# Revision of buffer-ring depth and of mark, semaphore and helper names in the hand-scheduled two-block attention kernel

A Trainium2 kernel in raw Bass, reviewed for correctness before it was run.

## The reference

~~~python
import numpy as np
import jax
import jax.numpy as jnp
def _softmax(x, axis=-1):
    return jax.nn.softmax(x, axis=axis)
def _gelu(x):
    return jax.nn.gelu(x, approximate=True)
def _silu(x):
    return jax.nn.silu(x)
def _sigmoid(x):
    return jax.nn.sigmoid(x)
def _layernorm(x, axis=-1, eps=1e-05):
    m = jnp.mean(x, axis=axis, keepdims=True)
    v = jnp.var(x, axis=axis, keepdims=True)
    return (x - m) / jnp.sqrt(v + eps)
def _scatter_add(tgt, idx, src, axis=0):
    return tgt.at[idx].add(src)
def _segment_sum(src, seg, n):
    return jax.ops.segment_sum(src, seg, n)
kernel_name = 'mk_pixart_seq_d2_seqx_r4_a295e5'
def setup_inputs(seed: int=0):
    np.random.seed(seed)
    _w = jnp.asarray
    def _rec_inputs():
        import jax
        import jax.numpy as jnp
        _rk = jax.random.key(seed)
        x = 7.22e-05 + 1 * jax.random.normal(jax.random.fold_in(_rk, 1), (16, 256, 256), jnp.float32)
        _lenS = 256 - jax.random.randint(jax.random.fold_in(_rk, 7), (16,), 0, max(1, 256 // 4) + 1, jnp.int32)
        _lenS2 = 256 - jax.random.randint(jax.random.fold_in(_rk, 8), (16,), 0, max(1, 256 // 4) + 1, jnp.int32)
        cond_1024 = 0.000887014 + 1.03683 * jax.random.normal(jax.random.fold_in(_rk, 11), (16, 256), jnp.float32)
        _ctx_1024P = jax.random.normal(jax.random.fold_in(_rk, 12), (16, 16, 256), jnp.float32)
        _ctx_1024c = jax.random.dirichlet(jax.random.fold_in(_rk, 512), 0.3 * jnp.ones((16,), jnp.float32), (16, 256))
        _ctx_1024t = jnp.einsum('bsk,bkd->bsd', _ctx_1024c, _ctx_1024P)
        _ctx_1024t = _ctx_1024t * jax.lax.rsqrt(jnp.mean(jnp.square(_ctx_1024t)) + 1e-12) * 0.953939
        ctx_1024 = 0.00086875 + 0.999764 * (_ctx_1024t + 0.3 * jax.random.normal(jax.random.fold_in(_rk, 612), (16, 256, 256), jnp.float32))
        return (x, cond_1024, ctx_1024)
    x, cond_1024, ctx_1024 = _rec_inputs()
    def _L0_xcond_setup():
        import jax, jax.numpy as jnp
        import numpy as np
        C = 256
        H = 16
        D = C // H
        WIN = 128
        SHIFT = 64
        TOPK = 16
        HID = 1024
        EPS = 1e-06
        def _ln(x):
            x32 = x.astype(jnp.float32)
            m = x32.mean(-1, keepdims=True)
            v = jnp.mean((x32 - m) ** 2, axis=-1, keepdims=True)
            return ((x32 - m) * jax.lax.rsqrt(v + EPS)).astype(x.dtype)
        def _self_attn(h, w_qkv, b_qkv, w_so, b_so):
            B, L, _ = h.shape
            qkv = h @ w_qkv + b_qkv
            qkv = jnp.roll(qkv, -SHIFT, axis=1)
            nw = L // WIN
            qkv = qkv.reshape(B, nw, WIN, 3, H, D)
            q, k, v = (qkv[:, :, :, 0], qkv[:, :, :, 1], qkv[:, :, :, 2])
            scores = jnp.einsum('bnqhd,bnkhd->bnhqk', q, k) / jnp.sqrt(jnp.float32(D)).astype(h.dtype)
            attn = jax.nn.softmax(scores, axis=-1)
            o = jnp.einsum('bnhqk,bnkhd->bnqhd', attn, v).reshape(B, L, C)
            o = jnp.roll(o, SHIFT, axis=1)
            return o @ w_so + b_so
        def _topk_cross_attn(h, ctx, w_q, b_q, w_kv, b_kv, w_co, b_co):
            B, L, _ = h.shape
            Lc = ctx.shape[1]
            q = (h @ w_q + b_q).reshape(B, L, H, D)
            kv = (ctx @ w_kv + b_kv).reshape(B, Lc, 2, H, D)
            k, v = (kv[:, :, 0], kv[:, :, 1])
            scores = jnp.einsum('bqhd,bkhd->bhqk', q, k) / jnp.sqrt(jnp.float32(D)).astype(h.dtype)
            top_s, top_i = jax.lax.top_k(scores, TOPK)
            attn = jax.nn.softmax(top_s, axis=-1)
            v_bh = jnp.transpose(v, (0, 2, 1, 3))
            vg = jnp.take_along_axis(v_bh[:, :, None, :, :], top_i[..., None], axis=3)
            o = jnp.einsum('bhqk,bhqkd->bqhd', attn, vg).reshape(B, L, C)
            return o @ w_co + b_co
        def _swiglu(h, w_m1, b_m1, w_m2, b_m2):
            u = h @ w_m1 + b_m1
            a, b = (u[..., :HID], u[..., HID:])
            return jax.nn.silu(a) * b @ w_m2 + b_m2
        key = jax.random.key(seed)
        ks = jax.random.split(key, 24)
        s = 0.02
        inp = {'x': jax.random.normal(ks[0], (2, 1024, C), jnp.float32), 'mod': jax.random.normal(ks[1], (2, C), jnp.float32), 'context': jax.random.normal(ks[2], (2, 256, C), jnp.float32), 'w_ada': jax.random.normal(ks[3], (C, 9 * C), jnp.float32) * s, 'b_ada': jnp.zeros((9 * C,), jnp.float32), 'w_qkv': jax.random.normal(ks[4], (C, 3 * C), jnp.float32) * s, 'b_qkv': jnp.zeros((3 * C,), jnp.float32), 'w_so': jax.random.normal(ks[5], (C, C), jnp.float32) * s, 'b_so': jnp.zeros((C,), jnp.float32), 'w_q': jax.random.normal(ks[6], (C, C), jnp.float32) * s, 'b_q': jnp.zeros((C,), jnp.float32), 'w_kv': jax.random.normal(ks[7], (C, 2 * C), jnp.float32) * s, 'b_kv': jnp.zeros((2 * C,), jnp.float32), 'w_co': jax.random.normal(ks[8], (C, C), jnp.float32) * s, 'b_co': jnp.zeros((C,), jnp.float32), 'w_m1': jax.random.normal(ks[9], (C, 2 * HID), jnp.float32) * s, 'b_m1': jnp.zeros((2 * HID,), jnp.float32), 'w_m2': jax.random.normal(ks[10], (HID, C), jnp.float32) * s, 'b_m2': jnp.zeros((C,), jnp.float32)}
        return inp
    _L0_xcond_all = _L0_xcond_setup()
    _L0_xcond_in = {k: v for k, v in _L0_xcond_all.items() if k in ('w_ada', 'b_ada', 'w_qkv', 'b_qkv', 'w_so', 'b_so', 'w_q', 'b_q', 'w_kv', 'b_kv', 'w_co', 'b_co', 'w_m1', 'b_m1', 'w_m2', 'b_m2')}
    del _L0_xcond_all
    def _L1_xcond_setup():
        import jax, jax.numpy as jnp
        import numpy as np
        EPS = 1e-05
        def _ada_ln(x, c, W_ss, b_ss):
            mu = jnp.mean(x, axis=-1, keepdims=True)
            var = jnp.mean((x - mu) ** 2, axis=-1, keepdims=True)
            h = (x - mu) / jnp.sqrt(var + EPS)
            ss = jax.nn.silu(c) @ W_ss + b_ss
            scale, bias = jnp.split(ss, 2, axis=-1)
            return (1.0 + scale)[:, None, :] * h + bias[:, None, :]
        key = jax.random.key(seed)
        ks = jax.random.split(key, 12)
        B, Lq, Lkv, H = (8, 512, 128, 256)
        s = 0.02
        return {'x_q': jax.random.normal(ks[0], (B, Lq, H), jnp.float32), 'x_kv': jax.random.normal(ks[1], (B, Lkv, H), jnp.float32), 't_vec': jax.random.normal(ks[2], (B, H), jnp.float32), 'Wq': jax.random.normal(ks[3], (H, H), jnp.float32) * s, 'bq': jnp.zeros((H,), jnp.float32), 'Wkv': jax.random.normal(ks[4], (H, 2 * H), jnp.float32) * s, 'bkv': jnp.zeros((2 * H,), jnp.float32), 'Wp': jax.random.normal(ks[5], (H, H), jnp.float32) * s, 'bp': jnp.zeros((H,), jnp.float32), 'Wss_q': jax.random.normal(ks[6], (H, 2 * H), jnp.float32) * s, 'bss_q': jnp.zeros((2 * H,), jnp.float32), 'Wss_kv': jax.random.normal(ks[7], (H, 2 * H), jnp.float32) * s, 'bss_kv': jnp.zeros((2 * H,), jnp.float32)}
    _L1_xcond_all = _L1_xcond_setup()
    _L1_xcond_in = {k: v for k, v in _L1_xcond_all.items() if k in ('Wq', 'bq', 'Wkv', 'bkv', 'Wp', 'bp', 'Wss_q', 'bss_q', 'Wss_kv', 'bss_kv')}
    del _L1_xcond_all
    return {'x': x, 'cond_1024': cond_1024, 'ctx_1024': ctx_1024, 'L0_xcond_w_ada': _L0_xcond_in['w_ada'], 'L0_xcond_b_ada': _L0_xcond_in['b_ada'], 'L0_xcond_w_qkv': _L0_xcond_in['w_qkv'], 'L0_xcond_b_qkv': _L0_xcond_in['b_qkv'], 'L0_xcond_w_so': _L0_xcond_in['w_so'], 'L0_xcond_b_so': _L0_xcond_in['b_so'], 'L0_xcond_w_q': _L0_xcond_in['w_q'], 'L0_xcond_b_q': _L0_xcond_in['b_q'], 'L0_xcond_w_kv': _L0_xcond_in['w_kv'], 'L0_xcond_b_kv': _L0_xcond_in['b_kv'], 'L0_xcond_w_co': _L0_xcond_in['w_co'], 'L0_xcond_b_co': _L0_xcond_in['b_co'], 'L0_xcond_w_m1': _L0_xcond_in['w_m1'], 'L0_xcond_b_m1': _L0_xcond_in['b_m1'], 'L0_xcond_w_m2': _L0_xcond_in['w_m2'], 'L0_xcond_b_m2': _L0_xcond_in['b_m2'], 'L1_xcond_Wq': _L1_xcond_in['Wq'], 'L1_xcond_bq': _L1_xcond_in['bq'], 'L1_xcond_Wkv': _L1_xcond_in['Wkv'], 'L1_xcond_bkv': _L1_xcond_in['bkv'], 'L1_xcond_Wp': _L1_xcond_in['Wp'], 'L1_xcond_bp': _L1_xcond_in['bp'], 'L1_xcond_Wss_q': _L1_xcond_in['Wss_q'], 'L1_xcond_bss_q': _L1_xcond_in['bss_q'], 'L1_xcond_Wss_kv': _L1_xcond_in['Wss_kv'], 'L1_xcond_bss_kv': _L1_xcond_in['bss_kv']}
def reference(x, cond_1024, ctx_1024, L0_xcond_w_ada, L0_xcond_b_ada, L0_xcond_w_qkv, L0_xcond_b_qkv, L0_xcond_w_so, L0_xcond_b_so, L0_xcond_w_q, L0_xcond_b_q, L0_xcond_w_kv, L0_xcond_b_kv, L0_xcond_w_co, L0_xcond_b_co, L0_xcond_w_m1, L0_xcond_b_m1, L0_xcond_w_m2, L0_xcond_b_m2, L1_xcond_Wq, L1_xcond_bq, L1_xcond_Wkv, L1_xcond_bkv, L1_xcond_Wp, L1_xcond_bp, L1_xcond_Wss_q, L1_xcond_bss_q, L1_xcond_Wss_kv, L1_xcond_bss_kv):
    import jax
    import jax.numpy as jnp
    def _L0_xcond_ref(x, mod, context, w_ada, b_ada, w_qkv, b_qkv, w_so, b_so, w_q, b_q, w_kv, b_kv, w_co, b_co, w_m1, b_m1, w_m2, b_m2):
        import jax, jax.numpy as jnp
        import numpy as np
        C = 256
        H = 16
        D = C // H
        WIN = 128
        SHIFT = 64
        TOPK = 16
        HID = 1024
        EPS = 1e-06
        def _ln(x):
            x32 = x.astype(jnp.float32)
            m = x32.mean(-1, keepdims=True)
            v = jnp.mean((x32 - m) ** 2, axis=-1, keepdims=True)
            return ((x32 - m) * jax.lax.rsqrt(v + EPS)).astype(x.dtype)
        def _self_attn(h, w_qkv, b_qkv, w_so, b_so):
            B, L, _ = h.shape
            qkv = h @ w_qkv + b_qkv
            qkv = jnp.roll(qkv, -SHIFT, axis=1)
            nw = L // WIN
            qkv = qkv.reshape(B, nw, WIN, 3, H, D)
            q, k, v = (qkv[:, :, :, 0], qkv[:, :, :, 1], qkv[:, :, :, 2])
            scores = jnp.einsum('bnqhd,bnkhd->bnhqk', q, k) / jnp.sqrt(jnp.float32(D)).astype(h.dtype)
            attn = jax.nn.softmax(scores, axis=-1)
            o = jnp.einsum('bnhqk,bnkhd->bnqhd', attn, v).reshape(B, L, C)
            o = jnp.roll(o, SHIFT, axis=1)
            return o @ w_so + b_so
        def _topk_cross_attn(h, ctx, w_q, b_q, w_kv, b_kv, w_co, b_co):
            B, L, _ = h.shape
            Lc = ctx.shape[1]
            q = (h @ w_q + b_q).reshape(B, L, H, D)
            kv = (ctx @ w_kv + b_kv).reshape(B, Lc, 2, H, D)
            k, v = (kv[:, :, 0], kv[:, :, 1])
            scores = jnp.einsum('bqhd,bkhd->bhqk', q, k) / jnp.sqrt(jnp.float32(D)).astype(h.dtype)
            top_s, top_i = jax.lax.top_k(scores, TOPK)
            attn = jax.nn.softmax(top_s, axis=-1)
            v_bh = jnp.transpose(v, (0, 2, 1, 3))
            vg = jnp.take_along_axis(v_bh[:, :, None, :, :], top_i[..., None], axis=3)
            o = jnp.einsum('bhqk,bhqkd->bqhd', attn, vg).reshape(B, L, C)
            return o @ w_co + b_co
        def _swiglu(h, w_m1, b_m1, w_m2, b_m2):
            u = h @ w_m1 + b_m1
            a, b = (u[..., :HID], u[..., HID:])
            return jax.nn.silu(a) * b @ w_m2 + b_m2
        m = jax.nn.silu(mod) @ w_ada + b_ada
        sh_msa, sc_msa, g_msa, sh_mca, sc_mca, g_mca, sh_mlp, sc_mlp, g_mlp = [m[:, i * C:(i + 1) * C][:, None, :] for i in range(9)]
        h = _ln(x) * (1 + sc_msa) + sh_msa
        h = _self_attn(h, w_qkv, b_qkv, w_so, b_so)
        x = x + h * g_msa
        h = _ln(x) * (1 + sc_mca) + sh_mca
        h = _topk_cross_attn(h, context, w_q, b_q, w_kv, b_kv, w_co, b_co)
        x = x + h * g_mca
        h = _ln(x) * (1 + sc_mlp) + sh_mlp
        h = _swiglu(h, w_m1, b_m1, w_m2, b_m2)
        x = x + h * g_mlp
        return x
    def _L1_xcond_ref(x_q, x_kv, t_vec, Wq, bq, Wkv, bkv, Wp, bp, Wss_q, bss_q, Wss_kv, bss_kv):
        import jax, jax.numpy as jnp
        import numpy as np
        EPS = 1e-05
        def _ada_ln(x, c, W_ss, b_ss):
            mu = jnp.mean(x, axis=-1, keepdims=True)
            var = jnp.mean((x - mu) ** 2, axis=-1, keepdims=True)
            h = (x - mu) / jnp.sqrt(var + EPS)
            ss = jax.nn.silu(c) @ W_ss + b_ss
            scale, bias = jnp.split(ss, 2, axis=-1)
            return (1.0 + scale)[:, None, :] * h + bias[:, None, :]
        B, Lq, H = x_q.shape
        Lkv = x_kv.shape[1]
        nh = 16
        dh = H // nh
        xq = _ada_ln(x_q, t_vec, Wss_q, bss_q)
        xkv = _ada_ln(x_kv, t_vec, Wss_kv, bss_kv)
        q = (xq @ Wq + bq).reshape(B, Lq, nh, dh)
        kv = (xkv @ Wkv + bkv).reshape(B, Lkv, 2, nh, dh)
        k = kv[:, :, 0]
        v = kv[:, :, 1]
        scores = jnp.einsum('bqhd,bkhd->bhqk', q, k) / jnp.sqrt(jnp.float32(dh))
        attn = jax.nn.softmax(scores, axis=-1)
        out = jnp.einsum('bhqk,bkhd->bqhd', attn, v).reshape(B, Lq, H)
        return x_q + (out @ Wp + bp)
    x = _L0_xcond_ref(x, cond_1024, ctx_1024, L0_xcond_w_ada, L0_xcond_b_ada, L0_xcond_w_qkv, L0_xcond_b_qkv, L0_xcond_w_so, L0_xcond_b_so, L0_xcond_w_q, L0_xcond_b_q, L0_xcond_w_kv, L0_xcond_b_kv, L0_xcond_w_co, L0_xcond_b_co, L0_xcond_w_m1, L0_xcond_b_m1, L0_xcond_w_m2, L0_xcond_b_m2)
    x = _L1_xcond_ref(x, ctx_1024, cond_1024, L1_xcond_Wq, L1_xcond_bq, L1_xcond_Wkv, L1_xcond_bkv, L1_xcond_Wp, L1_xcond_bp, L1_xcond_Wss_q, L1_xcond_bss_q, L1_xcond_Wss_kv, L1_xcond_bss_kv)
    return x
_drawn_inputs = setup_inputs
def setup_inputs(seed=0):
    import zlib
    import numpy as np
    out = dict(_drawn_inputs(seed))
    spreads = {'L0_xcond_b_ada': (0.0, 0.389),
     'L0_xcond_b_qkv': (0.0, 0.8),
     'L0_xcond_b_so': (0.0, 0.37),
     'L0_xcond_b_q': (0.0, 0.8),
     'L0_xcond_b_kv': (0.0, 0.8),
     'L0_xcond_b_co': (0.0, 0.409),
     'L0_xcond_b_m1': (0.0, 0.8),
     'L0_xcond_b_m2': (0.0, 1.388),
     'L1_xcond_bq': (0.0, 2.0),
     'L1_xcond_bkv': (0.0, 0.8),
     'L1_xcond_bp': (0.0, 0.631),
     'L1_xcond_bss_q': (0.0, 2.0),
     'L1_xcond_bss_kv': (0.0, 2.0)}
    factors = {'L0_xcond_w_qkv': 8.0,
     'L0_xcond_w_so': 6.081,
     'L0_xcond_w_q': 5.125,
     'L0_xcond_w_kv': 3.439,
     'L0_xcond_w_co': 3.212,
     'L0_xcond_w_m1': 6.137,
     'L0_xcond_w_m2': 6.121,
     'L1_xcond_Wq': 57.86,
     'L1_xcond_Wss_q': 64.0,
     'L1_xcond_Wkv': 3.855,
     'L1_xcond_Wp': 3.72,
     'L1_xcond_Wss_kv': 8.0}
    for name, (base, spread) in spreads.items():
        noise = np.random.default_rng([zlib.crc32(name.encode()), seed]).standard_normal(out[name].shape)
        drawn = base * np.exp(spread * noise) if base else spread * noise
        out[name] = jnp.asarray(drawn.astype(out[name].dtype))
    for name, factor in factors.items():
        out[name] = (out[name] * factor).astype(out[name].dtype)
    return out
~~~

## The kernel before

This version passed the check below.

Parts that the change does not touch are left out, as marked.

~~~python
from contextlib import ExitStack
import concourse.bass as bass
import concourse.mybir as mybir
F32 = mybir.dt.float32
F16 = mybir.dt.float16
BF16 = mybir.dt.bfloat16
ALU = mybir.AluOpType
ACT = mybir.ActivationFunctionType
AX = mybir.AxisListType
P = 128
SLOT = 32
FAR = 2.0 ** 100
class Program:
    TAIL = {"sp": 2000.0, "pe": 315.0, "act": 269.0, "dve": 242.0, "pool": 190.0}
    def __init__(self, nc, ctx):
        self.nc, self.ctx = nc, ctx
        self.queue = {"sp": [], "pe": [], "act": [], "dve": [], "pool": []}
        self.waited = {e: {} for e in self.queue}
        self.count, self.sems, self.marks = {}, {}, {}
        self.clock = {e: 0.0 for e in self.queue}
        self.busy = {e: 0.0 for e in self.queue}
        self.done = {}
# ... lines 23 to 25 left out
    def sem(self, name):
        if name not in self.sems:
            self.sems[name] = self.ctx.enter_context(self.nc.semaphore(name))
# ... lines 29 to 43 left out
    def wait(self, engine, *marks):
        for mark in marks:
            name, value = mark
            self.clock[engine] = max(self.clock[engine], self.done[mark])
            if self.waited[engine].get(name, 0) >= value:
                continue
            self.waited[engine][name] = value
# ... lines 51 to 68 left out
def build(nc, A, out):
    B, L, C = A["x"].shape
    H = 16
    D = C // H
    TOP = 16
    SHIFT = 64
    HID = A["L0_xcond_w_m2"].shape[0]
    CC = C // P
    LT = L // P
    HC = HID // P
    G4 = P // SLOT
    NG = H // G4
    assert (CC, LT, NG, D) == (2, 2, 4, 16) and TOP == 16 and SHIFT * 2 == P
    QSCALE = float(D) ** -0.5
    with ExitStack() as ctx:
        prog = Program(nc, ctx)
        op, wait = prog.op, prog.wait
        def sb(name, shape, dt):
            return ctx.enter_context(nc.sbuf_tensor(name, shape, dt))
        def ring(name, n, shape, dt):
            return Ring([sb(f"{name}{i}", shape, dt) for i in range(n)], prog.done)
        def psum(name, n):
            return Ring([ctx.enter_context(nc.psum_tensor(f"{name}{i}", [P, 512], F32)) for i in range(n)], prog.done)
# ... lines 92 to 96 left out
        NB = {"ada": 18, "qkv": 6, "so": 2, "q": 2, "kv": 4, "co": 2, "m1": 16, "m2": 2,
# ... lines 98 to 107 left out
        NBR = rows
# ... lines 109 to 111 left out
        W = {}
        for name, src, k, n, scale in (
            ("qkv", "L0_xcond_w_qkv", CC, 3 * C, 1.0), ("so", "L0_xcond_w_so", CC, C, 1.0),
            ("q", "L0_xcond_w_q", CC, C, QSCALE), ("kv", "L0_xcond_w_kv", CC, 2 * C, 1.0),
            ("co", "L0_xcond_w_co", CC, C, 1.0), ("m1", "L0_xcond_w_m1", CC, 2 * HID, 1.0),
            ("m2", "L0_xcond_w_m2", HC, C, 1.0), ("Wq", "L1_xcond_Wq", CC, C, QSCALE),
            ("Wkv", "L1_xcond_Wkv", CC, 2 * C, 1.0), ("Wp", "L1_xcond_Wp", CC, C, 1.0),
        ):
            W[name] = dict(src=A[src].rearrange("(k p) n -> p k n", p=P), k=k, n=n, scale=scale,
                           hi=sb(f"w_{name}_hi", [P, k, n], F16), lo=sb(f"w_{name}_lo", [P, k, n], F16))
        NA = NB["ada"]
        cond_T = sb("cond_T", [P, CC, B], F32)
# ... lines 124 to 138 left out
        self_parts = ring("self_parts", 2, [P, 2, CC, L], F16)
        top_parts = ring("top_parts", 1, [P, 2, CC, L], F16)
        last_k_parts = ring("last_k_parts", 1, [P, 2, CC, L], F16)
        last_q_parts = ring("last_q_parts", 1, [P, 2, CC, L], F16)
        values = {kind: ring(f"v_{kind}", n, [P, LT, H, SLOT], F32) for kind, n in
                  (("soft", 3), ("top", 2))}
        tanh_ring = ring("tanh", 2, [P, 2, L], F32)
        gated_ring = ring("gated", 2, [P, 2, L], F32)
        hid_ring = ring("hid", 1, [P, 2, HC, L], F16)
        prob_ring = ring("prob", 4, [P, 512], F32)
        osum_ring = ring("osum", 3, [P, NG, L], F32)
        recip_ring = ring("recip", 4, [P, H], F32)
        rest_ring = ring("rest", 4, [P, L], F32)
        best_ring = ring("best", 4, [P, LT, 8], F32)
        far_ring = ring("far", 10, [P, LT, L], BF16)
        rowmax_ring = ring("rowmax", 3, [P, 8, LT, 8], F32)
        guard_ring = ring("guard", 3, [16, P], F16)
        NR = 3 * D
        PARTS = {"q": (0, 1, 0), "k": (0, 0, 1)}
        stacks, slots = {}, []
        for pair_of in (("top0", "top1"), ("soft0", "soft1")):
            halves = {w: sb(f"{w}_stack_{pair_of[0]}_{pair_of[1]}", [P, H, L], F16) for w in "qk"}
            for name, base in zip(pair_of, (0, P // 2)):
                slots.append(dict(
                    name=name, tile=halves, base=base,
                    q=halves["q"][base:base + NR + 1, :, :], k=halves["k"][base:base + NR + 1, :, :],
                    dq=nc.dram_tensor(f"dq_{name}", (2, C, L), F16, kind="Internal").ap(),
                    dk=nc.dram_tensor(f"dk_{name}", (2, C, L), F16, kind="Internal").ap(),
                    dm=nc.dram_tensor(f"dm_{name}", (H, LT, P), F16, kind="Internal").ap()))
# ... lines 168 to 175 left out
        def mm(o, lhsT, rhs, start, stop, signal=None):
            n = cols(rhs)
            ns = (0.43 if lhsT.dtype == F16 and n == L else 0.7) * n
            return op("pe", lambda e: e.matmul(o, lhsT, rhs, start=start, stop=stop), signal,
                      ns=128.0 * n / L if n >= P and lhsT.free_size() == SLOT else max(27.0, ns))
        def turn(o, i, signal=None):
            n = i.partition_size()
# ... lines 183 to 186 left out
        def dma(o, i, signal):
            return op("sp", lambda e: e.dma_start(o, i), signal, 16, ns=60.0, after=600.0)
        def dve(o, emit, signal=None, n=None):
            return op("dve", emit, signal, ns=((n or cols(o)) + 66) / 0.96)
# ... lines 191 to 204 left out
        def pool_tt(o, a, b, f, signal=None):
            per = 165.0 if f == ALU.pow else 1.95
            return op("pool", lambda e: e.tensor_tensor(o, a, b, f), signal, ns=150 + per * cols(o))
        def pool_ts(o, a, s1, s2, f0, f1, signal=None):
            return op("pool", lambda e: e.tensor_scalar(o, a, s1, s2, f0, f1), signal,
                      ns=(300 if cols(o) == L else 160) + cols(o) / 1.2)
        def prologue():
            marks = prog.marks
            z = op("pool", lambda e: e.memset(ident32[:, :], 0.0), "const")
            z = op("pool", lambda e: e.memset(ident16[:, :], 0.0), "const")
            wait("pool", z)
            for t in (ident32, ident16):
                one = op("pool", lambda e, t=t: e.affine_select(
                    out=t[:, :], in_=t[:, :], compare_op=ALU.not_equal, fill=1.0, base=0,
                    pattern=[[-1, P]], channel_multiplier=1), "const")
            marks["const"] = one
            op("dve", lambda e: e.memset(minus_half[:, :], -0.5), "const_dve")
            for kind in stacks:
                for s in stacks[kind].tiles:
                    lo = s["base"] + SLOT
                    op("dve", lambda e, s=s, lo=lo: e.memset(s["tile"]["k"][lo:lo + SLOT, :, :], 1.0), "const_dve")
            for v in [v for r in values.values() for v in r.tiles]:
                marks["const2"] = op("dve", lambda e, v=v: e.memset(v[:, :, :, D:SLOT], 1.0), "const_dve")
            for name, src in bias_src.items():
                at = bias_at[name]
                m = dma(bias_rows[at:at + NB[name], :], A[src].rearrange("(m p) -> m p", p=P), "small_in")
            m = dma(cond, A["cond_1024"], "small_in")
            wait("pe", marks["const"], m)
            i, bank, _ = bank_any.take()
            turn(bank[:, 0:NBR], bias_rows)
            for c in range(CC):
                t = turn(bank[:, 128 + B * c:128 + B * (c + 1)], cond[:, c * P:(c + 1) * P], "pe_pre")
# ... lines 237 to 255 left out
            turn_no = [0]
            def staged(src, k, n):
                i = turn_no[0] % 2
                turn_no[0] += 1
                wait("sp", *stage_free[i])
                view = stage[i][:, 0:k * n].rearrange("p (k n) -> p k n", k=k)
                return i, view, dma(view, src, f"stage_in{i}")
            def modulation(dst, src, bias, m0, n):
                si, view, landed = staged(
                    A[src].rearrange("(k p) n -> p k n", p=P)[:, :, m0 * P:(m0 + n) * P], CC, n * P)
                i, bank, free = bank_any.take()
                wait("pe", landed, marks["cond"], *free)
                for m in range(n):
                    for c in range(CC):
# ... lines 270 to 340 left out
        def held(*rings):
            while not all(r.ready() for r in rings):
                yield
            at = max(min(r.free_at[i] for i in r.idle) for r in rings)
# ... lines 345 to 353 left out
        def together(*steps):
# ... lines 355 to 358 left out
            for g in steps:
                prog.parts.append([prog.now, run(g), False])
            while left[0]:
                yield
        def modulated(name):
            while name not in prog.marks:
                yield
            yield from due(prog.marks[name])
            wait("act", prog.marks[name], prog.marks["bias"])
        def split_in(w):
            while "mark" not in w:
                yield
        def layer_norm(src, src_marks, scale, shift, eps, result):
            yield from due(*src_marks)
            yield from held(stats_ring, mv_ring, rstd_ring, norm_ring)
            si, stats, sfree = stats_ring.take()
            mi, mv, mfree = mv_ring.take()
            ri, rstd, rfree = rstd_ring.take()
            ni, norm, nfree = norm_ring.take()
            wait("dve", *src_marks, *sfree, *mfree)
            for t in range(LT):
                m = dve(None, lambda e, t=t: e.bn_stats(stats[:, t, :], src[:, t, :]), "dve_ln", C)
            yield
            wait("dve", m)
            for t in range(LT):
                m = dve(None, lambda e, t=t: e.bn_aggr(mv[:, t, :], stats[:, t, :]), "dve_ln", 26)
            stats_ring.release(si, m)
            yield
            wait("pool", m, prog.marks["const2"], *rfree, *nfree)
            m = pool_ts(rstd[:, 0, :], mv[:, :, 1], eps, 1.0, ALU.add, ALU.mult, "pool_ln")
            wait("pool", m)
            m = pool_tt(rstd[:, 1, :], rstd[:, 0, :], minus_half[:, :], ALU.pow, "pool_ln")
            wait("pool", m)
            m = pool_tt(rstd[:, 0, :], mv[:, :, 0], rstd[:, 1, :], ALU.mult, "pool_ln")
            wait("pool", m)
            m = pool_ts(rstd[:, 2, :], rstd[:, 0, :], -1.0, 0.0, ALU.mult, ALU.add, "pool_ln")
            mv_ring.release(mi, m)
            wait("pool", m)
            for t in range(LT):
                m = pool_ts(norm[:, t, :], src[:, t, :], rstd[:, 1, t:t + 1], rstd[:, 2, t:t + 1],
                            ALU.mult, ALU.add, "pool_ln")
            rstd_ring.release(ri, m)
# ... lines 401 to 403 left out
            yield from bank_to_split(result)
            bi, bank, bfree = bank_any.take()
            wait("pe", m, *bfree)
            for c in range(CC):
                for t in range(LT):
# ... lines 409 to 415 left out
        def split(bi, bank, mark, affine, result):
# ... lines 417 to 430 left out
            yield
            wait("pool", m)
            m2 = pool_tt(pair[:, 1, :, :], full[:, :, :], pair[:, 0, :, :], ALU.subtract, "pool_split")
            full_ring.release(fi, m2)
            result.update(pair=pair, index=pi, marks=[m, m2])
            yield
        def project(bank_at, w, cols, pair, chunks, signal):
            for k in range(chunks):
                for n, (a, b) in enumerate((("hi", 0), ("hi", 1), ("lo", 0))):
                    last = k == chunks - 1 and n == 2
                    m = mm(bank_at, w[a][:, k, cols], pair[:, b, k, :], k == 0 and n == 0, last,
                           signal if last else None)
            return m
        def to_stack(slot, which, res):
            s, name, d = slot[which], slot["name"] + which, slot["d" + which]
            wait("sp", prog.marks["const2"], *res["marks"], *slot.get("free_d" + which, []))
            for part in range(2):
                m = dma(d[part].rearrange("(c p) l -> p c l", p=P), res["pair"][:, part, :, :], f"to_{name}")
            res["ring"].release(res["index"], m)
            wait("sp", m, *slot.get("free", []))
            for r, part in enumerate(PARTS[which]):
                m = dma(s[r * D:(r + 1) * D, :, :], d[part].rearrange("(h d) l -> d h l", d=D), f"from_{name}")
            slot["free_d" + which] = [m]
            slot[which + "_mark"] = m
        def project_values(w, col0, h, ring, v):
            yield from split_in(w)
            yield from held(bank_any, ring)
            bi, bank, bfree = bank_any.take()
            v["ring"] = ring
            v["index"], v["tile"], vfree = ring.take()
            pair = h["pair"]
            wait("pe", *h["marks"], w["mark"], prog.marks["const2"], *bfree)
            for t in range(LT):
                o = bank[:, t * C:(t + 1) * C]
                for k in range(CC):
                    for n, (a, b) in enumerate(((0, "hi"), (1, "hi"), (0, "lo"))):
                        last = k == CC - 1 and n == 2
                        m = mm(o, pair[:, a, k, t * P:(t + 1) * P], w[b][:, k, col0:col0 + C],
                               k == 0 and n == 0, last,
                               "pe_v" if last and t == LT - 1 else None)
            h["reads"] = h.get("reads", []) + [m]
            yield
            wait("act", m, *vfree)
            v["mark"] = act(v["tile"][:, :, :, 0:D].rearrange("p t h d -> p (t h) d"),
                            bank[:, :].rearrange("p (g d) -> p g d", d=D), ACT.Copy, "act_v")
            bank_any.release(bi, v["mark"])
        def project_parts(w, col0, bias, h, pairs, res):
            yield from split_in(w)
            yield from bank_to_split(res, pairs)
            bi, bank, bfree = bank_any.take()
            wait("pe", *h["marks"], w["mark"], *bfree)
            for c in range(CC):
                m = project(bank[:, c * L:(c + 1) * L], w, slice(col0 + c * P, col0 + (c + 1) * P), h["pair"], CC,
                            "pe_qk")
            h["reads"] = h.get("reads", []) + [m]
            yield from split(bi, bank, m, [(None, bias(c)) for c in range(CC)], res)
        def query_bias(j):
            return lambda c: q_bias[:, CC * j + c:CC * j + c + 1]
        def bias_at_chunk(at):
            return lambda c: bias_col[:, at + c:at + c + 1]
        def guard(slot, rm, h0, n, mark, done):
            yield from held(bank_any, guard_ring)
            bi, bank, bfree = bank_any.take()
            gi, g, gfree = guard_ring.take()
            wait("pe", mark, *bfree)
            m = turn(bank[0:n * LT, 0:P], rm[:, 0:n, :, 0].rearrange("p h t -> p (h t)"), "pe_turn")
            yield
            wait("act", m, *gfree)
            m = act(g[0:n * LT, :], bank[0:n * LT, 0:P], ACT.Copy, "act_guard", scale=-1.0)
            bank_any.release(bi, m)
            name = slot["name"]
            wait("sp", m, *slot.get(("free_dm", h0), []))
            m = dma(slot["dm"][h0:h0 + n].rearrange("h t l -> (h t) l"), g[0:n * LT, :], f"to_m{name}_{h0}")
            guard_ring.release(gi, m)
            wait("sp", m, *slot.get("free", []))
            m = dma(slot["q"][NR:NR + 1, h0:h0 + n, :],
                    slot["dm"][h0:h0 + n].rearrange("(o h) t l -> o h (t l)", o=1), f"from_m{name}_{h0}")
            slot["free_dm", h0] = [m]
            done["mark"] = m
            yield
        def attend_group(slot, osum, g, window, far, marks):
            q, k, v = slot["q"], slot["k"], slot["v"]["tile"]
            step = 2 if window else 1
            todo = []
            yield from held(bank_out)
            out_bank = bank_out.take()
            for h0 in range(g * G4, (g + 1) * G4, step):
                yield from held(bank_any, prob_ring)
                bi, bank, bfree = bank_any.take()
                pi, prob, pfree = prob_ring.take()
                wait("pe", slot["v"]["mark"], slot["q_mark"], slot["k_mark"], prog.marks["const2"], *marks, *bfree)
                for h in range(h0, h0 + step):
                    for t in range(LT):
                        if window:
                            at = ((h - h0) * LT + t) * P
                            m = mm(bank[:, at:at + P], k[:, h, t * P:(t + 1) * P], q[:, h, t * P:(t + 1) * P],
                                   True, True, "pe_prob")
                            continue
                        o = bank[:, t * L:(t + 1) * L]
                        m = mm(o, k[:, h, t * P:(t + 1) * P], q[:, h, :], True, far is None,
                               "pe_prob" if far is None else None)
                        if far is not None:
                            fi, ftile, fmark = far[h % G4]
                            wait("pe", fmark)
                            for j in range(LT):
                                m = mm(o[:, j * P:(j + 1) * P], ftile[:, j, t * P:(t + 1) * P], ident16[:, :],
                                       False, j == LT - 1, "pe_prob" if j == LT - 1 else None)
                if far is not None:
                    far_ring.release(far[h0 % G4][0], m)
                wait("act", m, *pfree)
                e = act(prob[:, :], bank[:, :], ACT.Exp, "act_exp")
                bank_any.release(bi, e)
                todo.append((h0, pi, prob, e))
                yield
                if len(todo) == 2:
                    values_of(*todo.pop(0), window, step, g, out_bank, v)
            while todo:
                m = values_of(*todo.pop(0), window, step, g, out_bank, v)
                if todo:
                    yield
            oi, obank, _ = out_bank
            wait("act", m, *osum["free"])
            osum["mark"] = act(osum["tile"][:, g, :], obank[:, 0:L], ACT.Copy, "act_osum")
            bank_out.release(oi, osum["mark"])
            return m
        def values_of(h0, pi, prob, e, window, step, g, out_bank, v):
            _, obank, ofree = out_bank
            wait("pe", e, *ofree)
            for h in range(h0, h0 + step):
                j = (h - g * G4) * SLOT
# ... lines 561 to 569 left out
        def row_maxima(slot, window, h8, done):
# ... lines 571 to 574 left out
            step = 2 if window else 1
            for h0 in range(h8, h8 + 8, step):
                yield from held(bank_any)
                bi, bank, bfree = bank_any.take()
                wait("pe", slot["q_mark"], slot["k_mark"], *bfree)
                for h in range(h0, h0 + step):
                    for t in range(LT):
                        if window:
                            at = ((h - h0) * LT + t) * P
                            m = mm(bank[:, at:at + P], q[0:NR, h, t * P:(t + 1) * P],
                                   k[0:NR, h, t * P:(t + 1) * P], True, True, "pe_score")
                        else:
                            m = mm(bank[:, t * L:(t + 1) * L], q[0:NR, h, t * P:(t + 1) * P], k[0:NR, h, :],
                                   True, True, "pe_score")
                yield from due(m)
                wait("dve", m, *rfree)
                m = dve_rowmax(rm[:, h0 - h8:h0 - h8 + step, :, 0],
                               bank[:, :].rearrange("p (h t k) -> p h t k", h=step, t=LT), "dve_max")
                bank_any.release(bi, m)
# ... lines 594 to 599 left out
            done = {}
            yield from together(*[row_maxima(slot, window, h8, done) for h8 in range(0, H, 8)])
            for g in range(NG):
                yield from due(done[g * G4 // 8 * 8])
                m = yield from attend_group(slot, osum, g, window, None, [done[g * G4 // 8 * 8]])
                yield
            slot["free"] = [m]
            slot["v"]["ring"].release(slot["v"]["index"], m)
        def finish_attention(osum, value_bias, w, scale, shift, X, result):
            yield from split_in(w)
            yield from due(osum["mark"])
            yield from held(norm_ring)
            ni, norm, nfree = norm_ring.take()
            for t in range(LT):
                yield from held(bank_any, recip_ring)
                bi, bank, bfree = bank_any.take()
                ri, rc, rfree = recip_ring.take()
                wait("pe", osum["mark"], *bfree)
                for g in range(NG):
                    m = turn(bank[:, g * P:(g + 1) * P], osum["tile"][:, g, t * P:(t + 1) * P],
                             "pe_turn" if g == NG - 1 else None)
                yield
                heads = bank[:, :].rearrange("p (h s) -> p h s", s=SLOT)
                wait("dve", m, *rfree, *nfree)
                m2 = dve_reciprocal(rc[:, :], heads[:, :, D], "dve_norm")
                yield
                wait("dve", m2)
                m2 = dve_tt(norm[:, t, :].rearrange("p (h d) -> p h d", d=D), heads[:, :, 0:D],
                            rc[:, :].unsqueeze(2).broadcast_to([P, H, D]), ALU.mult, "dve_norm")
                bank_any.release(bi, m2)
                recip_ring.release(ri, m2)
            osum_ring.release(osum["index"], m)
            yield
            res = {}
            yield from bank_to_split(res)
            bi, bank, bfree = bank_any.take()
            wait("pe", m2, *bfree)
            for c in range(CC):
                for t in range(LT):
                    m = turn(bank[:, c * L + t * P:c * L + (t + 1) * P], norm[:, t, c * P:(c + 1) * P],
                             "pe_turn" if (c, t) == (CC - 1, LT - 1) else None)
            norm_ring.release(ni, m)
            yield from split(bi, bank, m, [(None, value_bias(c)) for c in range(CC)], res)
            yield from held(bank_any)
            bi, bank, bfree = bank_any.take()
            wait("pe", *res["marks"], w["mark"], *bfree)
            for c in range(CC):
                m = project(bank[:, c * L:(c + 1) * L], w, slice(c * P, (c + 1) * P), res["pair"], CC, "pe_out")
            pair_ring.release(res["index"], m)
            yield
            yield from add_rows(bi, bank, m, scale, shift, X, result)
        def add_rows(bi, bank, mark, scale, shift, X, result):
# ... lines 652 to 659 left out
            yield from held(bank_any)
            bi, bank, bfree = bank_any.take()
            wait("pe", m, *bfree)
            for t in range(LT):
                for c in range(CC):
                    m = turn(bank[:, t * C + c * P:t * C + (c + 1) * P], full[:, c, t * P:(t + 1) * P],
                             "pe_turn" if (c, t) == (CC - 1, LT - 1) else None)
            full_ring.release(fi, m)
            yield
            wait("dve", m, *result["marks"])
            m = dve_tt(X[:, :, :], X[:, :, :], bank[:, :].rearrange("p (t c) -> p t c", t=LT), ALU.add, "dve_x")
            bank_any.release(bi, m)
            result["marks"] = [m]
            yield
        projected, attended, x_of, top_keys, top_slot, top_osum, mlp_in = {}, {}, {}, {}, {}, {}, {}
        after_mlp, last_keys, last_query, last_osum = {}, {}, {}, {}
        top_scores, top_maxima, top_groups = [], [], []
        def roll_copy(b, tile, load, signal, src=None):
            dram = A["x"] if load else out
            for rows, at in ((slice(SHIFT, SHIFT + P), tile[:, 0, :]),
                             (slice(SHIFT + P, L), tile[0:L - SHIFT - P, 1, :]),
                             (slice(0, SHIFT), tile[L - SHIFT - P:P, 1, :])):
                m = dma(at, dram[b, rows, :], signal) if load else dma(dram[b, rows, :], at, signal)
            return m
        def ada_at(i, b, src=ada):
            return lambda c: src[:, 2 * i + c, b:b + 1]
        def load_part():
            for b in range(B):
                yield from held(X_ring)
                xi, X, xfree = X_ring.take()
                wait("sp", *xfree)
                m = roll_copy(b, X, True, f"x_in{xi}")
                x_of[b] = dict(index=xi, tile=X, marks=[m])
                yield
                while b - 1 not in projected and b > 0:
                    yield
        def self_part():
            yield from modulated("ada_self")
            for b in range(B):
                while b not in x_of:
                    yield
                xs = x_of[b]
                h = {}
                yield from layer_norm(xs["tile"], xs["marks"], ada_at(1, b), ada_at(0, b), 1e-6, h)
                w = W["qkv"]
                p = dict(q={}, k={}, v={})
# ... lines 706 to 730 left out
        def query_part():
            yield from modulated("ada_top")
            for b in range(B):
# ... lines 734 to 736 left out
                X = xs["tile"]
# ... lines 738 to 750 left out
        def load_context(b, cm):
            ci, ct, cfree = ctx_ring.take()
            wait("sp", *cfree)
            cm["mark"] = dma(ct[:, :, :], A["ctx_1024"][b].rearrange("(t p) c -> p t c", p=P), f"ctx_in{ci}")
            cm["index"], cm["tile"] = ci, ct
        def top_keys_part():
# ... lines 757 to 759 left out
            for b in range(B):
# ... lines 761 to 767 left out
                bi, bank, bfree = bank_any.take()
                wait("pe", cm["mark"], *bfree)
                for c in range(CC):
                    for t in range(LT):
# ... lines 772 to 783 left out
        def top_scores_part():
            for b in range(B):
# ... lines 786 to 790 left out
                for h in range(H):
# ... lines 792 to 794 left out
                    bi, bank, bfree = bank_any.take()
                    wait("pe", slot["q_mark"], slot["k_mark"], *bfree)
                    for t in range(LT):
                        m = mm(bank[:, t * L:(t + 1) * L], q[0:NR, h, t * P:(t + 1) * P], k[0:NR, h, :],
# ... lines 799 to 801 left out
        def top_part():
            for b in range(B):
                for g in range(NG):
# ... lines 805 to 807 left out
                    for hj in range(G4):
# ... lines 809 to 816 left out
                        for t in range(LT):
                            yield from held(rest_ring)
                            rests.append(rest_ring.take())
                        wait("dve", m, *rfree, *efree, *ffree)
                        top8 = [dve_max8(rm[:, hj, t, :], bank[:, t * L:(t + 1) * L], "dve_top")
                                for t in range(LT)]
# ... lines 823 to 838 left out
                        best_ring.release(e8, m)
                        wait("pool", m)
                        m2 = pool_ts(ftile[:, :, :], ftile[:, :, :], FAR, -1.0, ALU.add, ALU.mult, "pool_far")
                        far.append((fi, ftile, m2))
# ... lines 843 to 872 left out
        def top_finish_part():
            yield from modulated("ada_mlp")
            for b in range(B):
# ... lines 876 to 878 left out
                X = xs["tile"]
# ... lines 880 to 884 left out
        def mlp_chunk(h, n2, hid, hfree, marks):
            yield from held(gated_ring)
            gi, gated, gfree = gated_ring.take()
            for n in range(n2, n2 + 2):
                yield from held(bank_any, tanh_ring)
                bi, bank, bfree = bank_any.take()
                ti, th, tfree = tanh_ring.take()
                wait("pe", *h["marks"], W["m1"]["mark"], *bfree)
                project(bank[:, 0:L], W["m1"], slice(n * P, (n + 1) * P), h["pair"], CC, None)
                m = project(bank[:, L:2 * L], W["m1"], slice(HID + n * P, HID + (n + 1) * P), h["pair"],
# ... lines 895 to 913 left out
            yield
            wait("pool", m1, *hfree)
            m2 = pool_tt(hid[:, 1, n2:n2 + 2, :], gated[:, :, :], hid[:, 0, n2:n2 + 2, :], ALU.subtract,
                         "pool_split")
            gated_ring.release(gi, m2)
            marks += [m1, m2]
        def mlp_part():
            for b in range(B):
                while b not in mlp_in:
                    yield
                xs, h = x_of[b], mlp_in[b]
                X = xs["tile"]
                yield from due(*h["marks"])
                yield from split_in(W["m2"])
                yield from held(hid_ring)
                hi_, hid, hfree = hid_ring.take()
                marks = []
                yield from together(*[mlp_chunk(h, n2, hid, hfree, marks) for n2 in range(0, HC, 2)])
                pair_ring.release(h["index"], *h["reads"])
                yield from due(*marks)
                yield from held(bank_any)
                bi, bank, bfree = bank_any.take()
                wait("pe", *marks, W["m2"]["mark"], *bfree)
                for c in range(CC):
                    m = project(bank[:, c * L:(c + 1) * L], W["m2"], slice(c * P, (c + 1) * P), hid, HC, "pe_mlp")
                hid_ring.release(hi_, m)
                yield
                yield from add_rows(bi, bank, m, lambda c, b=b: half_gate[:, c, b:b + 1],
                                    lambda c, b=b: gate_bias[:, 2 * CC + c, b:b + 1], X, xs)
                after_mlp[b] = True
        def last_keys_part():
            yield from modulated("ada_last")
            for b in range(B):
                while b not in top_slot:
                    yield
                yield from held(ctx_ring, last_k_parts)
                cm = {}
                load_context(b, cm)
                yield
                h, k, v = {}, {}, {}
                yield from layer_norm(cm["tile"], [cm["mark"]], ada_at(0, b, sskv), ada_at(1, b, sskv), 1e-5, h)
                ctx_ring.release(cm["index"], h["read"])
                yield from together(
                    project_parts(W["Wkv"], 0, bias_at_chunk(bias_at["bkv"]), h, last_k_parts, k),
                    project_values(W["Wkv"], C, h, values["soft"], v))
                pair_ring.release(h["index"], *h["reads"])
                last_keys[b] = k, v
                yield
        def last_query_part():
            yield from modulated("ada_last")
            for b in range(B):
                while b not in after_mlp:
                    yield
                yield from held(last_q_parts)
                xs = x_of[b]
                h, q = {}, {}
                yield from layer_norm(xs["tile"], xs["marks"], ada_at(0, b, ssq), ada_at(1, b, ssq), 1e-5, h)
                yield from project_parts(W["Wq"], 0, query_bias(2), h, last_q_parts, q)
                pair_ring.release(h["index"], *h["reads"])
                last_query[b] = q
                yield
        def last_part(first):
            for b in range(first, B, 2):
                while b not in last_keys or b not in last_query:
                    yield
                yield from held(stacks["soft"])
                ki, slot, _ = stacks["soft"].take()
                k, slot["v"] = last_keys[b]
                to_stack(slot, "k", k)
                to_stack(slot, "q", last_query[b])
                yield
                yield from held(osum_ring)
                oi, ot, ofree = osum_ring.take()
                osum = dict(index=oi, tile=ot, free=ofree)
                yield from attend(slot, False, osum)
                stacks["soft"].release(ki)
                last_osum[b] = osum
        def last_finish_part():
            for b in range(B):
                while b not in last_osum:
                    yield
                xs = x_of[b]
                X = xs["tile"]
                yield from finish_attention(last_osum[b], bias_at_chunk(bias_at["bkv"] + CC), W["Wp"], None,
                                            lambda c: bias_col[:, bias_at["bp"] + c:bias_at["bp"] + c + 1], X, xs)
                wait("sp", *xs["marks"])
                m = roll_copy(b, X, False, f"x_out{xs['index']}")
                X_ring.release(xs["index"], m)
# ... lines 1002 to 1025 left out
        for name, n in prog.count.items():
            if name[:3] in ("to_", "x_o"):
                wait("sp", (name, n))
        block = ctx.enter_context(nc.Block())
        @block.sync
# ... lines 1031 to 1049 left out
def kernel(**inputs):
# ... lines 1051 to 1055 left out
    for name, value in inputs.items():
        a = np.ascontiguousarray(value)
        arrays[f"in_{name}"] = a
        aps[name] = nc.dram_tensor(f"in_{name}", a.shape, mybir.dt.from_np(a.dtype), kind="ExternalInput").ap()
    shape = inputs["x"].shape
    out = nc.dram_tensor("out_x", shape, F32, kind="ExternalOutput").ap()
# ... lines 1062 to 1065 left out
~~~

## The change

The change gives the attention probabilities one more buffer, so that the exponentials on the Activation engine can run further ahead of the value matmuls that consume them. It also gives clearer names to the constant-fill semaphore and its mark, the weight-readiness helper, the scratch-release keys and the MLP completion table. An unused parameter of `roll_copy` is dropped. The arithmetic and the dependency structure are meant to stay as they were.

~~~diff
--- before.py
+++ after.py
@@ -144,9 +144,9 @@
                   (("soft", 3), ("top", 2))}
         tanh_ring = ring("tanh", 2, [P, 2, L], F32)
         gated_ring = ring("gated", 2, [P, 2, L], F32)
         hid_ring = ring("hid", 1, [P, 2, HC, L], F16)
-        prob_ring = ring("prob", 4, [P, 512], F32)
+        prob_ring = ring("prob", 5, [P, 512], F32)
         osum_ring = ring("osum", 3, [P, NG, L], F32)
         recip_ring = ring("recip", 4, [P, H], F32)
         rest_ring = ring("rest", 4, [P, L], F32)
         best_ring = ring("best", 4, [P, LT, 8], F32)
@@ -217,15 +217,15 @@
                 one = op("pool", lambda e, t=t: e.affine_select(
                     out=t[:, :], in_=t[:, :], compare_op=ALU.not_equal, fill=1.0, base=0,
                     pattern=[[-1, P]], channel_multiplier=1), "const")
             marks["const"] = one
-            op("dve", lambda e: e.memset(minus_half[:, :], -0.5), "const_dve")
+            op("dve", lambda e: e.memset(minus_half[:, :], -0.5), "filled")
             for kind in stacks:
                 for s in stacks[kind].tiles:
                     lo = s["base"] + SLOT
-                    op("dve", lambda e, s=s, lo=lo: e.memset(s["tile"]["k"][lo:lo + SLOT, :, :], 1.0), "const_dve")
+                    op("dve", lambda e, s=s, lo=lo: e.memset(s["tile"]["k"][lo:lo + SLOT, :, :], 1.0), "filled")
             for v in [v for r in values.values() for v in r.tiles]:
-                marks["const2"] = op("dve", lambda e, v=v: e.memset(v[:, :, :, D:SLOT], 1.0), "const_dve")
+                marks["ones_filled"] = op("dve", lambda e, v=v: e.memset(v[:, :, :, D:SLOT], 1.0), "filled")
             for name, src in bias_src.items():
                 at = bias_at[name]
                 m = dma(bias_rows[at:at + NB[name], :], A[src].rearrange("(m p) -> m p", p=P), "small_in")
             m = dma(cond, A["cond_1024"], "small_in")
@@ -364,9 +364,9 @@
             while name not in prog.marks:
                 yield
             yield from due(prog.marks[name])
             wait("act", prog.marks[name], prog.marks["bias"])
-        def split_in(w):
+        def weights_ready(w):
             while "mark" not in w:
                 yield
         def layer_norm(src, src_marks, scale, shift, eps, result):
             yield from due(*src_marks)
@@ -383,9 +383,9 @@
             for t in range(LT):
                 m = dve(None, lambda e, t=t: e.bn_aggr(mv[:, t, :], stats[:, t, :]), "dve_ln", 26)
             stats_ring.release(si, m)
             yield
-            wait("pool", m, prog.marks["const2"], *rfree, *nfree)
+            wait("pool", m, prog.marks["ones_filled"], *rfree, *nfree)
             m = pool_ts(rstd[:, 0, :], mv[:, :, 1], eps, 1.0, ALU.add, ALU.mult, "pool_ln")
             wait("pool", m)
             m = pool_tt(rstd[:, 1, :], rstd[:, 0, :], minus_half[:, :], ALU.pow, "pool_ln")
             wait("pool", m)
@@ -442,25 +442,25 @@
                            signal if last else None)
             return m
         def to_stack(slot, which, res):
             s, name, d = slot[which], slot["name"] + which, slot["d" + which]
-            wait("sp", prog.marks["const2"], *res["marks"], *slot.get("free_d" + which, []))
+            wait("sp", prog.marks["ones_filled"], *res["marks"], *slot.get("scratch_free_" + which, []))
             for part in range(2):
                 m = dma(d[part].rearrange("(c p) l -> p c l", p=P), res["pair"][:, part, :, :], f"to_{name}")
             res["ring"].release(res["index"], m)
             wait("sp", m, *slot.get("free", []))
             for r, part in enumerate(PARTS[which]):
                 m = dma(s[r * D:(r + 1) * D, :, :], d[part].rearrange("(h d) l -> d h l", d=D), f"from_{name}")
-            slot["free_d" + which] = [m]
+            slot["scratch_free_" + which] = [m]
             slot[which + "_mark"] = m
         def project_values(w, col0, h, ring, v):
-            yield from split_in(w)
+            yield from weights_ready(w)
             yield from held(bank_any, ring)
             bi, bank, bfree = bank_any.take()
             v["ring"] = ring
             v["index"], v["tile"], vfree = ring.take()
             pair = h["pair"]
-            wait("pe", *h["marks"], w["mark"], prog.marks["const2"], *bfree)
+            wait("pe", *h["marks"], w["mark"], prog.marks["ones_filled"], *bfree)
             for t in range(LT):
                 o = bank[:, t * C:(t + 1) * C]
                 for k in range(CC):
                     for n, (a, b) in enumerate(((0, "hi"), (1, "hi"), (0, "lo"))):
@@ -474,9 +474,9 @@
             v["mark"] = act(v["tile"][:, :, :, 0:D].rearrange("p t h d -> p (t h) d"),
                             bank[:, :].rearrange("p (g d) -> p g d", d=D), ACT.Copy, "act_v")
             bank_any.release(bi, v["mark"])
         def project_parts(w, col0, bias, h, pairs, res):
-            yield from split_in(w)
+            yield from weights_ready(w)
             yield from bank_to_split(res, pairs)
             bi, bank, bfree = bank_any.take()
             wait("pe", *h["marks"], w["mark"], *bfree)
             for c in range(CC):
@@ -498,15 +498,15 @@
             wait("act", m, *gfree)
             m = act(g[0:n * LT, :], bank[0:n * LT, 0:P], ACT.Copy, "act_guard", scale=-1.0)
             bank_any.release(bi, m)
             name = slot["name"]
-            wait("sp", m, *slot.get(("free_dm", h0), []))
+            wait("sp", m, *slot.get(("scratch_free_m", h0), []))
             m = dma(slot["dm"][h0:h0 + n].rearrange("h t l -> (h t) l"), g[0:n * LT, :], f"to_m{name}_{h0}")
             guard_ring.release(gi, m)
             wait("sp", m, *slot.get("free", []))
             m = dma(slot["q"][NR:NR + 1, h0:h0 + n, :],
                     slot["dm"][h0:h0 + n].rearrange("(o h) t l -> o h (t l)", o=1), f"from_m{name}_{h0}")
-            slot["free_dm", h0] = [m]
+            slot["scratch_free_m", h0] = [m]
             done["mark"] = m
             yield
         def attend_group(slot, osum, g, window, far, marks):
             q, k, v = slot["q"], slot["k"], slot["v"]["tile"]
@@ -517,9 +517,9 @@
             for h0 in range(g * G4, (g + 1) * G4, step):
                 yield from held(bank_any, prob_ring)
                 bi, bank, bfree = bank_any.take()
                 pi, prob, pfree = prob_ring.take()
-                wait("pe", slot["v"]["mark"], slot["q_mark"], slot["k_mark"], prog.marks["const2"], *marks, *bfree)
+                wait("pe", slot["v"]["mark"], slot["q_mark"], slot["k_mark"], prog.marks["ones_filled"], *marks, *bfree)
                 for h in range(h0, h0 + step):
                     for t in range(LT):
                         if window:
                             at = ((h - h0) * LT + t) * P
@@ -605,9 +605,9 @@
                 yield
             slot["free"] = [m]
             slot["v"]["ring"].release(slot["v"]["index"], m)
         def finish_attention(osum, value_bias, w, scale, shift, X, result):
-            yield from split_in(w)
+            yield from weights_ready(w)
             yield from due(osum["mark"])
             yield from held(norm_ring)
             ni, norm, nfree = norm_ring.take()
             for t in range(LT):
@@ -671,11 +671,11 @@
             bank_any.release(bi, m)
             result["marks"] = [m]
             yield
         projected, attended, x_of, top_keys, top_slot, top_osum, mlp_in = {}, {}, {}, {}, {}, {}, {}
-        after_mlp, last_keys, last_query, last_osum = {}, {}, {}, {}
+        mlp_done, last_keys, last_query, last_osum = {}, {}, {}, {}
         top_scores, top_maxima, top_groups = [], [], []
-        def roll_copy(b, tile, load, signal, src=None):
+        def roll_copy(b, tile, load, signal):
             dram = A["x"] if load else out
             for rows, at in ((slice(SHIFT, SHIFT + P), tile[:, 0, :]),
                              (slice(SHIFT + P, L), tile[0:L - SHIFT - P, 1, :]),
                              (slice(0, SHIFT), tile[L - SHIFT - P:P, 1, :])):
@@ -923,9 +923,9 @@
                     yield
                 xs, h = x_of[b], mlp_in[b]
                 X = xs["tile"]
                 yield from due(*h["marks"])
-                yield from split_in(W["m2"])
+                yield from weights_ready(W["m2"])
                 yield from held(hid_ring)
                 hi_, hid, hfree = hid_ring.take()
                 marks = []
                 yield from together(*[mlp_chunk(h, n2, hid, hfree, marks) for n2 in range(0, HC, 2)])
@@ -939,9 +939,9 @@
                 hid_ring.release(hi_, m)
                 yield
                 yield from add_rows(bi, bank, m, lambda c, b=b: half_gate[:, c, b:b + 1],
                                     lambda c, b=b: gate_bias[:, 2 * CC + c, b:b + 1], X, xs)
-                after_mlp[b] = True
+                mlp_done[b] = True
         def last_keys_part():
             yield from modulated("ada_last")
             for b in range(B):
                 while b not in top_slot:
@@ -961,9 +961,9 @@
                 yield
         def last_query_part():
             yield from modulated("ada_last")
             for b in range(B):
-                while b not in after_mlp:
+                while b not in mlp_done:
                     yield
                 yield from held(last_q_parts)
                 xs = x_of[b]
                 h, q = {}, {}
~~~

## The check

The check is the build for the chip, then a run in the instruction-level simulator with its race detector on. The run must end, and the outputs must be finite and agree with the reference within bounds. The ways it can end:

A. it passes
B. a data race: two accesses to the same memory (SBUF, PSUM or DRAM) that nothing orders, a PSUM bank conflict among them
C. a semaphore race: a wait that different increments can meet, or an increment or clear that is not ordered with a wait and can change what the wait sees
D. deadlock or hang: instructions wait on each other for ever, whether the build finds the cycle, the simulator stops, or the run times out
E. NaN or inf turns up in an output or on the way
F. wrong values: finite, but they differ from the reference by more than the check allows
G. a read of memory that was never written or still holds another tile's data, or an access out of bounds
H. the build refuses the kernel: no space, an operand or instruction that the hardware rules do not allow, or a check of the builder such as low-precision accumulation
I. the chip stops the program with an error

## The review, before the run

**SBUF space.** This is the only resource the change consumes. `ring("prob", 5, [P, 512], F32)` adds 512 × 4 = 2048 bytes per partition. Counted from the visible declarations, before the change:
- The hi/lo weights take 49152 bytes.
- The four stack tiles take 32768 bytes.
- The five value tiles take 20480 bytes.
- The remaining visible rings take 64256 bytes.

That is 166656 bytes, or 168704 with the fifth buffer. Identities, biases and modulation tables add roughly 4 KiB. The Trainium skill's SBUF page gives about 208 KiB usable, so roughly 39 KiB remains. The X, context, norm, pair, full and staging buffers must fit there, and their depths are not shown. At 2 KiB each for X, context and norm tiles, that area could be well filled. This place deserves the least trust.

**The prob ring itself.** The Activation engine writes a slot after `wait("act", m, *pfree)`. PE reads it in `values_of` after `wait("pe", e, *ofree)`. The waits come from the ring and do not depend on its depth. An active group holds one undrained entry while it asks for its second, and drains at `if len(todo) == 2`. A fifth slot can only relax that demand. `held(bank_any, prob_ring)` takes both resources together or neither.

**Changed schedule.** Ring readiness feeds the modelled clock, so the interleaving of the parts may differ. Each op is still queued after the marks it waits on exist, so queue order remains a topological order. A PSUM bank is rewritten only after `*bfree`, and `bank_any.release(bi, e)` follows the exponential. A circular hold among rings that only a new interleaving reaches is possible, but more probability slots do not suggest one.

**Constant fill semaphore.** All three visible memset sites move from `"const_dve"` to `"filled"`. One engine increments it in order. `marks["ones_filled"]` keeps the value of the last value-tile memset, so waiting on it also covers `minus_half` and the stack rows of ones. The readers shown all use the new key: `layer_norm`, `to_stack`, `project_values` and `attend_group`. The final drain matches `name[:3] in ("to_", "x_o")`. Neither the old nor the new name matches it, so the drain is unchanged.

**DRAM scratch reuse.** `to_stack` reads `"scratch_free_" + which` and stores the same key after the last `from_` DMA. `guard` reads and writes `("scratch_free_m", h0)`. A key changed on one side only would silently drop a wait, because `.get` defaults to `[]`. Both sides match here. The next `to_` write therefore still waits for the previous reads. The two `to_` and three `from_` DMAs are waited on at their cumulative total, which agrees with the Trainium skill's rule on DMA completion semaphores.

**Stack rows.** The ones cover rows 32 to 63 of each half. `to_stack` overwrites rows 0 to 47 after `ones_filled`, leaving row 48 of k at one. Guards write row 48 of q after `slot["free"]`. The score matmuls read `0:NR`, so they do not touch that row.

**Renamed Python objects.** All shown calls to `split_in` become `weights_ready`. The shown definition, store and test of `after_mlp` become `mlp_done`. Both visible callers of `roll_copy` pass four arguments. An old name in an omitted line would stop the build, but the visible replacement is consistent throughout.

**PSUM, shapes and numerics.** No operand, partition base, matmul flag or dtype changes. Probability tiles are fully written as `prob[:, :]` before PE reads them, so the new buffer exposes no unwritten bytes. Split products, top-k masking and softmax are untouched, so values should match the version that passed.

The remaining doubt is mainly capacity, then an omitted reference to an old name.

Chances: A 0.82, B 0.03, C 0.01, D 0.03, E 0.005, F 0.01, G 0.01, H 0.08, I 0.005.

Forecast: A

## The result

The version passed the check.

## Which parts matter

Each of these was run through the same check:

- the change without its part at lines 148 to 221 (from `prob_ring = ring("prob", 4, [P, 512], F32)`) of the kernel before: passed the check

## Why

The change touches one resource, the SBUF taken by a fifth probability buffer. Everything else in it renames a semaphore, a mark, dictionary keys, a table and a helper, or drops an unused parameter. The full version passed, and so did the version with the part at lines 148 to 221 left out.

**Space.** `ring("prob", 5, [P, 512], F32)` costs 512 × 4 = 2048 more bytes per partition. The visible weights, stacks, values and rings then total 168704 bytes: 49152 for weights, 32768 for stacks, 20480 for values and 66304 for the other rings. The review's figure for usable space is about 208 KiB. The remaining buffers are in omitted lines, so the sum alone does not prove a fit; the accepted build does. How much is left is not settled.

**The fifth slot.** Activation writes a slot after `wait("act", m, *pfree)`. PE reads it after `wait("pe", e, *ofree)`. The release is in omitted lines and the change leaves it alone. The visible code that uses the ring names no depth, so one more slot makes `held(bank_any, prob_ring)` easier to satisfy. The left-out run shows that four slots also pass with the other renames in place. The fifth is therefore not needed for correctness, and its effect on time was not run.

**Fill semaphore.** All visible DVE fills now signal `"filled"`. If `stacks` holds the four slots built above it and each fill counts one, that is one for `minus_half`, four for the stack rows and five for the value tiles. `marks["ones_filled"]` then stands for ten. A wait for all ten covers every fill, including the `minus_half` that Pool reads in `layer_norm`.

Line 221 is the `minus_half` fill. With lines 148 to 221 left out, that fill stays on `"const_dve"` while the rest use `"filled"`. The count waited on no longer includes it, yet the check passed. DVE program order or a wait in an omitted line may have been enough there; the evidence does not say which.

**Scratch reuse in DRAM.** `*slot.get("scratch_free_" + which, [])` guards the next write of `d[part]` against earlier `from_` reads. The matching store is `slot["scratch_free_" + which] = [m]`. In `guard`, `("scratch_free_m", h0)` appears on both sides. Renaming only one side would raise no Python error: `.get` would return `[]` and the wait would vanish. Whether another wait would still cover that case was not run.

**Other renames.** A left-over `prog.marks["const2"]` or `split_in` would stop the build with a Python error. The definition, store and test of `mlp_done` agree. If the store and the test named two different existing dictionaries, `last_query_part` could never get past its test or go on too early. No such mismatch is visible, and the pass gives no sign of one in the omitted lines that the run reaches.

**Order of waits.** `wait` reads `self.done[mark]`, so a wait can only be queued on a mark that already exists. A new interleaving from the larger ring cannot add a wait on a signal that is queued later. A circular hold among rings was a remaining way to stop, and the pass rules it out for this schedule.

**Values.** No operand, flag, shape or dtype in the arithmetic changes. `act(prob[:, :], bank[:, :], ACT.Exp, "act_exp")` fills the whole new tile before PE reads it.

## On a chip

No chip run is shown. The scratch hand-over rests on `wait("sp", m, ...)` naming the full running count after both `to_` DMAs, which the Trainium skill's DMA page says is what shows the data has landed. Whether the fifth buffer helps on the chip is shown by nothing.

## The review in hindsight

The forecast was right. What decided it was pairing each renamed key with its counterpart, above all the remark that "A key changed on one side only would silently drop a wait, because `.get` defaults to `[]`", and the byte count for the new buffer. That count is correct as far as the declarations are visible.

The step on the fill semaphore was right. It says "One engine increments it in order", but the count alone is already enough: a single semaphore counts every fill, so its final value includes `minus_half` whatever the order. The left-out run splits that count over two semaphores and still passes, so the check does not depend on keeping them together.

## What to carry to other kernels

When a ring gets deeper, add up the bytes per partition and look for code that assumes the old depth. When names change, check each lookup that has a default first, since a missed key there drops a wait silently, while a missed subscript or function name stops the build once its line runs; check membership tests such as `b not in mlp_done` as well, since a wrong table there need not raise an error. When several fills share one semaphore and nothing else raises it, a wait on the final count covers them all; if one is moved to another semaphore, look for what still orders its reader.
